# A change to a kernel

A Trainium2 kernel in raw Bass for eight cores. Each change is traced through the code before it is run; then its result is given, and at the end why.

## The inputs

From the reference program:

~~~python
kernel_name = 'mk_xattn_ffn_d2_seqx_r8_0dd54a'
~~~

The reference program's inputs, by name, type and shape, before any split over the cores:

~~~text
x: float32 [8, 256, 256]
ctx_2048: float32 [8, 64, 256]
L0_xattn_ln_w: float32 [256]
L0_xattn_ln_b: float32 [256]
L0_xattn_wq: float32 [2048, 256]
L0_xattn_wq_scale: float32 []
L0_xattn_q_in_scale: float32 [256]
L0_xattn_wqx: float32 [2048, 256]
L0_xattn_wqx_scale: float32 []
L0_xattn_qx_in_scale: float32 [256]
L0_xattn_wk: float32 [1024, 256]
L0_xattn_wk_scale: float32 []
L0_xattn_k_in_scale: float32 [256]
L0_xattn_wv: float32 [1024, 256]
L0_xattn_wv_scale: float32 []
L0_xattn_v_in_scale: float32 [256]
L0_xattn_w_kv_x: float32 [2048, 256]
L0_xattn_qln_w: float32 [128]
L0_xattn_qln_b: float32 [128]
L0_xattn_kln_w: float32 [128]
L0_xattn_kln_b: float32 [128]
L0_xattn_qxln_w: float32 [128]
L0_xattn_qxln_b: float32 [128]
L0_xattn_kxln_w: float32 [128]
L0_xattn_kxln_b: float32 [128]
L0_xattn_wproj: float32 [256, 4096]
L0_xattn_proj_w_scale: float32 []
L0_xattn_proj_in_scale: float32 []
L0_xattn_proj_smooth: float32 [4096]
L0_ffn_expert_bias: float32 [8]
L0_ffn_gate_w: float32 [8, 256]
L0_ffn_w1: float32 [8, 128, 256]
L0_ffn_w2: float32 [8, 256, 128]
L0_ffn_w3: float32 [8, 128, 256]
L0_ffn_sw1: float32 [128, 256]
L0_ffn_sw2: float32 [256, 128]
L0_ffn_sw3: float32 [128, 256]
L1_xattn_wq: float32 [256, 256]
L1_xattn_bq: float32 [256]
L1_xattn_wkv: float32 [512, 256]
L1_xattn_bkv: float32 [512]
L1_xattn_wp: float32 [256, 256]
L1_xattn_bp: float32 [256]
L1_ffn_select_weight: float32 [8, 256, 8]
L1_ffn_select_mean_diff: float32 [8, 256]
L1_ffn_imp_center: float32 [8]
L1_ffn_imp_slope: float32 [8]
L1_ffn_lora_update: float32 [8, 256, 8]
L1_ffn_lora_degen: float32 [8, 256, 8]
L1_ffn_bias_w: float32 [8, 256]
L1_ffn_debias_w: float32 [8, 256]
~~~

## The kernel

This version passes the check below. Parts that the changes do not touch are left out, as marked.

~~~python
import concourse.bass as bass
from concourse import mybir
from contextlib import ExitStack
import numpy as np
F32 = mybir.dt.float32
F32R = mybir.dt.float32r
BF16 = mybir.dt.bfloat16
F16 = mybir.dt.float16
U16 = mybir.dt.uint16
U32 = mybir.dt.uint32
ALU = mybir.AluOpType
ACT = mybir.ActivationFunctionType
AX = mybir.AxisListType
CORES = 8
B, S, SC, D, HD = 1, 256, 64, 256, 128
G, NH = 8, 16
KT = D // 128
TT = S // 128
NG = G * HD
EPS = 1e-5
FP8_MAX = 448.0
HEAD_SCALE = 1.0 / float(np.sqrt(HD))
Q_IN, QX_IN, K_IN, V_IN = range(4)
# ... lines 24 to 29 left out
        self.engine, self.semaphore, self.count = engine, semaphore, 0
    def tick(self, instruction):
        self.count += 1
        return instruction.then_inc(self.semaphore, 1)
    def settle(self):
        self.engine.wait_ge(self.semaphore, self.count)
# ... lines 36 to 38 left out
def keep_busy(nc, bank, ident, products):
    for _ in range(products):
        nc.tensor.matmul(bank[:, 0:128], ident[:], ident[:], start=True, stop=True)
def spread(column, shape):
    return column.unsqueeze(2).to_broadcast(shape)
class Programs:
    def __init__(self, sync, gpsimd, scalar, vector, tensor):
        self.sync, self.gpsimd, self.scalar, self.vector, self.tensor = sync, gpsimd, scalar, vector, tensor
def attention_layer0(nc, sem, sb, early_sb, ps, P, work, w_q, xs_parts, x, ctxT, x1, x1_ready, ident, minus_half,
                     kT_done, q_done, qT_ready):
    PROJECTED_LATER, CAT_SLOTS = 3, 4
    STEPS = range(-2, NH + PROJECTED_LATER)
    KINDS = (K_IN, Q_IN, QX_IN, V_IN)
    K_BANKS, CK_BANK, V_BANK, CV_BANKS = ((2, 3), (6, 7)), 4, 5, (5, 4)
    CHUNK = 512
    HALF_G = CHUNK // HD
    w_out = sb("w_out", [128, 2 * NH, D], BF16)
    params = sb("params", [128, PARAMS])
    vin = params[:, 0:KT * 6].rearrange("p (t n) -> p t n", t=KT)
# ... lines 58 to 60 left out
    in_scale = sb("in_scale", [128, 4, KT])
    in_affine = sb("in_affine", [128, 4, KT, 2])
# ... lines 63 to 68 left out
    xs_hi, xs_lo = xs_parts[:, 0], xs_parts[:, 1]
    k_rstd = sb("k_rstd", [128, 2, TT, HALF_G])
    k_shift = sb("k_shift", [128, 2, HALF_G])
    kx_var = sb("kx_var", [2 * SC, HALF_G])
    kx_rstd = sb("kx_rstd", [2 * SC, HALF_G])
    kx_shift = sb("kx_shift", [2 * SC, HALF_G])
    kxT = sb("kxT", [128, HALF_G, 2, SC])
    vx = sb("vx", [2 * SC, NG])
    q_stats = sb("q_stats", [128, TT, 4, 3])
# ... lines 78 to 80 left out
    p = sb("p", [128, 2, TT, S])
# ... lines 82 to 84 left out
    pT = sb("pT", [128, 2, TT, S])
    pxT = sb("pxT", [TT * SC, 2, S])
    y = sb("y", [128, 2, 2 * S], BF16)
    clipped = sb("clipped", [128, 2, 2 * S], F16)
    cat = sb("cat", [128, CAT_SLOTS, 2, S], F16)
    kT, v, qT = (work[:, i * G * S:(i + 1) * G * S] for i in range(3))
    q_work = work[:, 3 * G * S:3 * G * S + 3 * TT * 4 * HD].rearrange("p (a t n) -> p a t n", a=3, t=TT)
    q_raw, q_norm = q_work[:, 0:2], q_work[:, 2]
    kT = kT.rearrange("p (g s) -> p g s", g=G)
# ... lines 94 to 98 left out
    y_in = early_sb("y_in", [128, 4, KT * S], BF16)
    clipped_in = early_sb("clipped_in", [128, 2, KT * S], F16)
    xq = early_sb("xq", [128, 2, KT, S], F16)
    k_stats = early_sb("k_stats", [128, 2, TT, HALF_G, 3])
    k_var = early_sb("k_var", [128, 2, TT, HALF_G])
    k_norm = early_sb("k_norm", [128, TT, NG])
    kx_stats = early_sb("kx_stats", [2 * SC, HALF_G, 3])
    kx_norm = early_sb("kx_norm", [2 * SC, CHUNK])
    ps_q, ps_s = ps[:, 0:2], ps[:, 2:4]
    ps_pxT = ps[:, 4, 0:128]
# ... lines 109 to 115 stand in the diff
    (params_in, ctx_in, w_kx_in, w_vx_in, w_k0_in, w_k1_in, w_v0_in, w_v1_in, w_out_in, x_in, consts_ready,
     scales_ready, exp_warmed, blocks_zeroed) = semaphores(
# ... lines 118 to 125 stand in the diff
                                      "kT0_ready kT1_ready v_done v0_ready v1_ready")
    (kx_done, kx_var_ready, kx_rstd_ready, kx_shift_ready, kx_norm_ready, kxT_done, kxT_ready, vx_done,
     vx_ready) = semaphores("kx_done kx_var_ready kx_rstd_ready kx_shift_ready kx_norm_ready kxT_done kxT_ready "
                            "vx_done vx_ready")
    (q_raw_ready, q_var_ready, q_rstd_ready, q_shift_ready, q_norm0_ready, q_norm1_ready, qT_done) = semaphores(
        "q_raw_ready q_var_ready q_rstd_ready q_shift_ready q_norm0_ready q_norm1_ready qT_done")
    (scores_done, top_ready, exp_ready, p_ready, pT_done, pT_ready, pv_done, y_ready, cat_ready,
     out_done) = semaphores("scores_done top_ready exp_ready p_ready pT_done pT_ready pv_done y_ready cat_ready out_done")
    dve_order, pool_order = semaphores("dve_order pool_order")
    def head(i):
        return 0 <= i < NH
    def scored(step):
        return {-2: 0, -1: -1}.get(step, step + 1)
    def group_at(step, ahead):
        g, odd = divmod(step + ahead, 2)
        return g if not odd and 0 <= g < G else None
    def raws_done(g):
        return TT * g
    def sync(sp):
        sp.dma_start(x[:], P["x"][0].rearrange("(p t) d -> p t d", p=128)).then_inc(x_in, 16)
        sp.dma_start(params[:], P["params"]).then_inc(params_in, 16)
        sp.dma_start(ctxT[:].rearrange("p t a s -> p (t a s)"), P["ctxT"]).then_inc(ctx_in, 16)
        for which, loaded in enumerate((w_kx_in, w_vx_in)):
            for half in range(2):
                sp.dma_start(w_kvx[:, which, half].rearrange("p t n -> p (t n)"), P["w_kvx"][which, half]
                             ).then_inc(loaded, 16)
    def gpsimd(pool, beside):
        pool_ticks = Ticks(pool, pool_order)
        tick, settle = pool_ticks.tick, pool_ticks.settle
        def keys_or_values_in(which, half, loaded):
            nc.gpsimd.dma_start(w_kv[:, which, half].rearrange("p t n -> p (t n)"), P["w_kv"][which, half]
                                ).then_inc(loaded, 16)
        def queries_in(g):
            nc.gpsimd.dma_start(w_q[:, g].rearrange("p t n -> p (t n)"), P["w_q"][g]).then_inc(w_q_in[g], 16)
        def output_in():
            nc.gpsimd.dma_start(w_out[:].rearrange("p c n -> p (c n)"), P["w_out"]).then_inc(w_out_in, 16)
        def power(var, out, var_ready, value, ready):
            pool.wait_ge(var_ready, value)
            rows, columns = out.shape
            nc.gpsimd.tensor_tensor(out, var, minus_half[0:rows, 0:columns], ALU.pow).then_inc(ready, 1)
# ... lines 166 to 172 left out
        def queries_normalised(g):
            pool.wait_ge(q_shift_ready, g + 1)
            wait(pool, qT_done, 2 * g)
            for j in range(4):
                cols = slice(j * HD, (j + 1) * HD)
                last = nc.gpsimd.tensor_scalar(q_norm[:, 0, cols], q_raw[:, g % 2, 0, cols], q_rstd[:, 0, j:j + 1],
                                               q_shift[:, j:j + 1], ALU.mult, ALU.add)
            last.then_inc(q_norm0_ready, 1)
        nc.gpsimd.memset(minus_half[:], -0.5).then_inc(consts_ready, 1)
        tick(nc.gpsimd.memset(ident[:], 0.0))
        keys_or_values_in(0, 0, w_k0_in)
        settle()
        nc.gpsimd.affine_select(out=ident[:], in_=ident[:], compare_op=ALU.not_equal, fill=1.0, base=0,
# ... lines 186 to 189 left out
        power(mv[:, :, 1], rstd[:], x_var_ready, 1, x_rstd_ready)
# ... lines 191 to 198 left out
        power(kx_var[:], kx_rstd[:], kx_var_ready, 1, kx_rstd_ready)
        keys_power(1)
        for g in range(4, G):
            queries_in(g)
        for n in STEPS:
            if (g := group_at(n, 4)) is not None:
                queries_power(g)
            if (g := group_at(n, 4)) is not None:
                queries_normalised(g)
# ... lines 208 to 220 stand in the diff
        def context_normalised():
            act.wait_ge(kx_shift_ready, 1)
            act.wait_ge(kx_rstd_ready, 1)
            for j in range(HALF_G):
                cols = slice(j * HD, (j + 1) * HD)
                last = nc.scalar.activation(kx_norm[:, cols], ps_kx[:, cols], ACT.Identity, scale=kx_rstd[:, j:j + 1],
                                            bias=kx_shift[:, j:j + 1])
            last.then_inc(kx_norm_ready, 1)
        def context_values_out(c):
            act.wait_ge(vx_done, c + 1)
            nc.scalar.activation(vx[:, c * CHUNK:(c + 1) * CHUNK], ps[:, CV_BANKS[c]], ACT.Copy
                                 ).then_inc(vx_ready, 1)
        def keys_normalised(half):
            act.wait_ge(k_shift_ready, half + 1)
            for j in range(HALF_G):
                at = half * CHUNK + j * HD
                last = nc.scalar.activation(k_norm[:, 0, at:at + HD], ps[:, K_BANKS[half][0], j * HD:(j + 1) * HD],
                                            ACT.Identity, scale=k_rstd[:, half, 0, j:j + 1],
                                            bias=k_shift[:, half, j:j + 1])
            last.then_inc(k_norm0_ready, 1)
        def keys_out(half):
            act.wait_ge(kT_done, 2 * half + 1)
            first = half * HALF_G
            nc.scalar.activation(kT[:, first:first + 2].rearrange("p g s -> p (g s)"), ps[:, K_BANKS[half][0]],
                                 ACT.Identity, scale=vec[:, 2:3], bias=vec[:, 3:4]).then_inc(kT0_ready, 1)
        def values_out(half):
            act.wait_ge(v_done, 2 * half + 1)
            nc.scalar.activation(v[:, 0, half * CHUNK:(half + 1) * CHUNK], ps[:, V_BANK], ACT.Copy
                                 ).then_inc(v0_ready, 1)
        def first_queries_normalised():
            act.wait_ge(q_shift_ready, 1)
            for j in range(4):
                cols = slice(j * HD, (j + 1) * HD)
                last = nc.scalar.activation(q_norm[:, 0, cols], ps_q[:, 0, cols], ACT.Identity,
                                            scale=q_rstd[:, 0, j:j + 1], bias=q_shift[:, j:j + 1])
            last.then_inc(q_norm0_ready, 1)
        def first_queries_out():
            act.wait_ge(qT_done, 1)
            nc.scalar.activation(qT[:, 0, 0, :], ps_q[:, 0, :], ACT.Identity, scale=q_affine[:, 0, 0:1],
                                 bias=q_affine[:, 0, 1:2]).then_inc(qT_ready, 1)
        def queries_raw(g):
            for t in range(TT):
                act.wait_ge(q_done, TT * g + t + 1)
                wait(act, (q_norm0_ready, q_norm1_ready)[t], g - 1)
                nc.scalar.activation(q_raw[:, g % 2, t, :], ps_q[:, t, :], ACT.Copy).then_inc(q_raw_ready, 1)
        def queries_out(g):
            for kind in range(2):
                act.wait_ge(qT_done, 2 * g + kind + 1)
                wait(act, scores_done, TT * (2 * g - 2))
                nc.scalar.activation(qT[:, g % 2, kind, :], ps_q[:, kind, :], ACT.Identity,
                                     scale=q_affine[:, kind, 0:1], bias=q_affine[:, kind, 1:2]).then_inc(qT_ready, 1)
        def exponentials(i):
            s = i % 2
            wait(act, pT_done, i - 1)
            for t in range(TT):
                act.wait_ge(top_ready, TT * i + t + 1)
                nc.scalar.activation(p[:, s, t], ps_s[:, t, 0:S], ACT.Exp, bias=top[:, s, t, 0:1],
                                     accum_out=total[:, s, t, 0:1])
                nc.scalar.activation(px[:, s, t], ps_s[:, t, S:S + SC], ACT.Exp, bias=top[:, s, t, 1:2],
# ... lines 280 to 288 left out
        def over_smooth(i):
            act.wait_ge(pv_done, i + 1)
            wait(act, cat_ready, i - 1)
            for part in range(2):
                c = part * NH + i
                last = nc.scalar.activation(y[:, i % 2, part * S:(part + 1) * S], ps_o[i][:, part, :], ACT.Copy,
# ... lines 295 to 297 left out
        nc.scalar.activation(exp_warm[:], minus_half[:, 0:1], ACT.Exp).then_inc(exp_warmed, 1)
        act.wait_ge(affine_ready, 1)
        act.wait_ge(zT_done, 1)
        input_scaled(0)
        input_scaled(1)
        act.wait_ge(scales_ready, 1)
# ... lines 304 to 328 stand in the diff
            if n >= 0 and head(scored(n)):
                exponentials(scored(n))
            if n == 0:
                act.wait_ge(blocks_zeroed, 1)
            if n == NH - 1:
# ... lines 334 to 339 left out
    def vector(dve, beside):
        ticks = Ticks(dve, dve_order)
        tick, settle = ticks.tick, ticks.settle
        def input_parameters():
            for kind in range(4):
                tick(nc.vector.tensor_scalar(inv_in[:, kind, :], vin[:, :, 2 + kind], FP8_SHIFT, None, ALU.mult))
# ... lines 346 to 348 left out
            for i, kind in enumerate(KINDS):
                last = nc.vector.tensor_tensor(in_affine[:, kind], vin[:, :, 0:2],
                                               spread(inv_in[:, kind], [128, KT, 2]), ALU.mult)
            last.then_inc(affine_ready, 1)
        def parameters():
            for kind in range(4):
                tick(nc.vector.tensor_scalar(in_scale[:, kind, :], vin[:, :, 2 + kind], sca[:, kind:kind + 1], FP8_SHIFT,
# ... lines 356 to 360 left out
            for kind in range(2):
                tick(nc.vector.tensor_scalar(q_affine[:, kind, :], vec[:, 4 * kind:4 * kind + 2], HEAD_SCALE, None,
                                             ALU.mult))
            settle()
            nc.vector.tensor_copy(in_scale[:, 0, 0:1], in_scale[:, 0, 0:1]).then_inc(scales_ready, 1)
        def statistics(src):
# ... lines 367 to 372 left out
            nc.vector.tensor_scalar(mv[:, :, 1], mv[:, :, 1], 1.0 + EPS, EPS * EPS, ALU.mult, ALU.add
                                    ).then_inc(x_var_ready, 1)
        def normalised():
            dve.wait_ge(x_rstd_ready, 1)
            for t in range(TT):
                last = nc.vector.tensor_scalar(z[:, t, :], x[:, t, :], mv[:, t, 0:1], rstd[:, t:t + 1],
                                               ALU.subtract, ALU.mult)
            last.then_inc(z_ready, 1)
        def fp8_rounded(values, clipped, out):
            tick(nc.vector.tensor_scalar(clipped, values, FP8_TOP, -FP8_TOP, ALU.min, ALU.max))
# ... lines 383 to 388 stand in the diff
            fp8_rounded(y_in[:, i], clipped_in[:, i % 2], xq[:, i % 2].rearrange("p k s -> p (k s)")
# ... lines 390 to 395 stand in the diff
                    in1=xs_hi[:, KINDS[i], kt, :].bitcast(F32), op0=ALU.mult, op1=ALU.subtract)
            last.then_inc(xs_ready, 1)
        def pair_statistics(stats, src):
            tick(nc.vector.bn_stats(stats.rearrange("p a n -> p (a n)"), src.rearrange("p (a f) -> p f a", a=2)))
# ... lines 400 to 410 stand in the diff
            dve.wait_ge(k_rstd_ready, half + 1)
            nc.vector.scalar_tensor_tensor(out=k_shift[:, half], in0=k_stats[:, half, 0, :, 1], scalar=-1.0,
                                           in1=k_rstd[:, half, 0], op0=ALU.mult, op1=ALU.mult
                                           ).then_inc(k_shift_ready, 1)
        def keys_normalised(half):
            for j in range(HALF_G):
                at = half * CHUNK + j * HD
                last = nc.vector.tensor_scalar(k_norm[:, 1, at:at + HD], ps[:, K_BANKS[half][1], j * HD:(j + 1) * HD],
                                               k_stats[:, half, 1, j, 1:2], k_rstd[:, half, 1, j:j + 1], ALU.subtract,
                                               ALU.mult)
            last.then_inc(k_norm1_ready, 1)
        def keys_out(half):
            dve.wait_ge(kT_done, 2 * half + 2)
            first = half * HALF_G + 2
            nc.vector.tensor_scalar(kT[:, first:first + 2].rearrange("p g s -> p (g s)"), ps[:, K_BANKS[half][1]],
                                    vec[:, 2:3], vec[:, 3:4], ALU.mult, ALU.add).then_inc(kT1_ready, 1)
        def values_out(half):
            dve.wait_ge(v_done, 2 * half + 2)
            nc.vector.tensor_copy(v[:, 1, half * CHUNK:(half + 1) * CHUNK], ps[:, V_BANK]).then_inc(v1_ready, 1)
        def context_statistics():
            dve.wait_ge(kx_done, 1)
            for j in range(0, HALF_G, 2):
                pair_statistics(kx_stats[:, j:j + 2], ps_kx[:, j * HD:(j + 2) * HD])
            variances(kx_var[:], kx_stats[:, :, 2], kx_var_ready)
        def context_shifts():
            dve.wait_ge(kx_rstd_ready, 1)
            nc.vector.scalar_tensor_tensor(out=kx_shift[:], in0=kx_stats[:, :, 1], scalar=-1.0, in1=kx_rstd[:],
                                           op0=ALU.mult, op1=ALU.mult).then_inc(kx_shift_ready, 1)
        def context_keys_out():
# ... lines 440 to 450 stand in the diff
                last = nc.vector.tensor_scalar(q_norm[:, 1, cols], ps_q[:, 1, cols], q_stats[:, 1, j, 1:2],
                                               q_rstd[:, 1, j:j + 1], ALU.subtract, ALU.mult)
            last.then_inc(q_norm1_ready, 1)
        def first_queries_out():
            dve.wait_ge(qT_done, 2)
            nc.vector.tensor_scalar(qT[:, 0, 1, :], ps_q[:, 1, :], q_affine[:, 1, 0:1], q_affine[:, 1, 1:2], ALU.mult,
                                    ALU.add).then_inc(qT_ready, 1)
        def query_statistics(g):
            for t in range(TT):
                dve.wait_ge(q_raw_ready, raws_done(g - 1) + t + 1)
                wait(dve, q_norm1_ready, g)
                for j in range(0, 4, 2):
                    pair_statistics(q_stats[:, t, j:j + 2], q_raw[:, g % 2, t, j * HD:(j + 2) * HD])
        def query_variances():
            variances(q_var[:], q_stats[:, :, :, 2], q_var_ready)
        def query_shifts(g):
            dve.wait_ge(q_rstd_ready, g + 1)
            wait(dve, q_norm0_ready, g)
            nc.vector.scalar_tensor_tensor(out=q_shift[:], in0=q_stats[:, 0, :, 1], scalar=-1.0, in1=q_rstd[:, 0, :],
                                           op0=ALU.mult, op1=ALU.mult).then_inc(q_shift_ready, 1)
        def queries_normalised(g):
            wait(dve, qT_done, 2 * g)
            for j in range(4):
                cols = slice(j * HD, (j + 1) * HD)
                last = nc.vector.tensor_scalar(q_norm[:, 1, cols], q_raw[:, g % 2, 1, cols], q_stats[:, 1, j, 1:2],
                                               q_rstd[:, 1, j:j + 1], ALU.subtract, ALU.mult)
            last.then_inc(q_norm1_ready, 1)
        def tops(i):
            s = i % 2
            for t in range(TT):
                dve.wait_ge(scores_done, TT * i + t + 1)
                nc.vector.tensor_reduce(top[:, s, t, 0:1], ps_s[:, t, 0:S], AX.X, ALU.max, negate=True)
                nc.vector.tensor_reduce(top[:, s, t, 1:2], ps_s[:, t, S:S + SC], AX.X, ALU.max, negate=True
# ... lines 484 to 499 left out
        def result(t):
            dve.wait_ge(out_done, NH)
            nc.vector.scalar_tensor_tensor(out=x1[:, t], in0=ps_out[:, t], scalar=out_scale[:, 0:1], in1=x[:, t],
                                           op0=ALU.mult, op1=ALU.add).then_inc(x1_ready, 1)
        dve.wait_ge(x_in, 16)
        statistics(x)
        dve.wait_ge(params_in, 16)
# ... lines 507 to 546 stand in the diff
                queries_normalised(1)
            if head(n - 2):
                output_rounded(n - 2)
            if (g := group_at(n, 5)) is not None:
                query_statistics(g)
            if n >= 0 and head(scored(n)):
                probabilities(scored(n))
            if (g := group_at(n, 4)) is not None and g != 1:
                query_shifts(g)
                queries_normalised(g)
            beside(n)
        return result
# ... lines 559 to 569 stand in the diff
            rows = slice(t * 128, (t + 1) * 128)
            for kt in range(KT):
                for n, part in enumerate((xs_hi, xs_lo)):
                    last = nc.tensor.matmul(out, part[:, kind, kt, rows], w[:, kt], start=kt + n == 0,
                                            stop=kt + n == KT)
            if done:
                last.then_inc(done, 1)
        def context_keys():
            pe.wait_ge(ctx_in, 16)
            pe.wait_ge(w_kx_in, 32)
            for kt in range(KT):
                for c in range(2):
                    last = nc.tensor.matmul(ps[c * SC:(c + 1) * SC, CK_BANK], ctxT[:, kt, 0],
                                            w_kvx[:, 0, c, kt], start=kt == 0, stop=kt == KT - 1,
                                            skip_group_check=True)
            last.then_inc(kx_done, 1)
        def context_keys_transposed():
            pe.wait_ge(kx_norm_ready, 1)
            for j in range(HALF_G):
                last = nc.tensor.transpose(ps[:, CK_BANK, j * 2 * SC:(j + 1) * 2 * SC],
                                           kx_norm[:, j * HD:(j + 1) * HD], ident[:])
            last.then_inc(kxT_done, 1)
        def context_values(c):
            pe.wait_ge((v1_ready, kxT_ready)[c], (2, 1)[c])
            pe.wait_ge(w_vx_in, 32)
            for kt in range(KT):
                last = nc.tensor.matmul(ps[:, CV_BANKS[c]], ctxT[:, kt].rearrange("p a s -> p (a s)"),
                                        w_kvx[:, 1, c, kt], start=kt == 0, stop=kt == KT - 1)
            last.then_inc(vx_done, 1)
        def keys(half):
            pe.wait_ge((w_k0_in, w_k1_in)[half], 16)
            pe.wait_ge(xs_ready, KINDS.index(K_IN) + 1)
            for t in range(TT):
                linear(ps[:, K_BANKS[half][t]], K_IN, t, w_kv[:, 0, half], k_done)
        def keys_transposed(half):
            pe.wait_ge(k_norm0_ready, half + 1)
            pe.wait_ge(k_norm1_ready, half + 1)
            for i in range(2):
# ... lines 608 to 612 left out
                last.then_inc(kT_done, 1)
        def values(t, half):
            pe.wait_ge((w_v0_in, w_v1_in)[half], 16)
            pe.wait_ge(xs_ready, KINDS.index(V_IN) + 1)
            if t:
                pe.wait_ge(v0_ready, half + 1)
            elif half:
                pe.wait_ge(v1_ready, half)
            linear(ps[:, V_BANK], V_IN, t, w_kv[:, 1, half], v_done)
        def queries(g):
            pe.wait_ge(w_q_in[g], 16)
            wait(pe, q_raw_ready, raws_done(g - 1))
            wait(pe, qT_ready, 2 if g == 1 else 2 * g - 2)
            places = [(n, t) for t in range(TT) for n in range(2)]
            for n, t in places if g else sorted(places):
                kind, cols = (Q_IN, QX_IN)[n], slice(n * 2 * HD, (n + 1) * 2 * HD)
                pe.wait_ge(xs_ready, KINDS.index(kind) + 1)
                linear(ps_q[:, t, cols], kind, t, w_q[:, g, :, cols], q_done if n else None)
# ... lines 631 to 642 left out
        def scores(i):
            g, s = divmod(i, 2)
            pe.wait_ge(qT_ready, 2 * g + 2)
            if i == 0:
                for ready in (kT0_ready, kT1_ready):
                    pe.wait_ge(ready, 1)
                pe.wait_ge(kxT_ready, 1)
            for t in range(TT):
# ... lines 651 to 653 left out
                nc.tensor.matmul(ps_s[:, t, S:S + SC], qT[:, g % 2, 1, rows], kxT[:, g % HALF_G, g // HALF_G], start=True, stop=True
                                 ).then_inc(scores_done, 1)
        def probabilities_transposed(i):
            s = i % 2
            wait(pe, pT_ready, i)
            if i == 0:
                pe.wait_ge(vx_ready, 2)
            for t in range(TT):
                pe.wait_ge(p_ready, TT * i + t + 1)
                rows = slice(t * 128, (t + 1) * 128)
                for k in range(TT):
                    nc.tensor.transpose(ps_pT[:, k, rows], p[:, s, t, k * 128:(k + 1) * 128], ident[:])
            nc.tensor.transpose(ps_pxT, px[:, s].rearrange("p t s -> p (t s)"), ident[:]).then_inc(pT_done, 1)
        def values_weighted(i):
            g, s = divmod(i, 2)
            cols = slice(g * HD, (g + 1) * HD)
# ... lines 670 to 672 left out
            if i == 0:
                for ready in (v0_ready, v1_ready, kT0_ready, kT1_ready):
# ... lines 675 to 678 left out
        def projected(i):
            pe.wait_ge(cat_ready, i + 1)
            if i == 0:
                pe.wait_ge(w_out_in, 16)
            for part in range(2):
                for t in range(TT):
                    last = nc.tensor.matmul(ps_out[:, t, :], cat[:, i % CAT_SLOTS, part, t * 128:(t + 1) * 128],
                                            w_out[:, part * NH + i, :], start=i + part + t == 0,
# ... lines 687 to 711 stand in the diff
                probabilities_transposed(n)
                values_weighted(n - 1)
                values_weighted(n)
            else:
                if head(n - 1) and n < NH:
                    values_weighted(n - 1)
                if head(n):
                    probabilities_transposed(n)
            if head(n - PROJECTED_LATER):
# ... lines 721 to 727 stand in the diff
def row_tile_layers(nc, sem, sb, ps, P, work, w_q, xs_parts, ctx2T, x1, x1_ready, ident, minus_half, freed, freed_at,
                    queries_done, queries_done_at, queries_left, queries_left_at, out, out_stored):
    E, HID = 8, 128
    NE = E + 1
    UNITS = TT * NE
# ... lines 733 to 751 left out
    p, pT = (work[:, i * TT * H * SC:(i + 1) * TT * H * SC] for i in range(2))
    p = p.rearrange("p (t n) -> p t n", t=TT)
    pT = pT.rearrange("p (t j s) -> p t j s", t=TT, j=PAIRS)
    z, x2, centered, rows, twice, kept, x2_biased, scaled, zT, rowsT = (
        work[:, 2 * TT * H * SC + i * TT * D:2 * TT * H * SC + (i + 1) * TT * D] for i in range(10))
# ... lines 757 to 782 left out
    half = sb("half", [128, TT, NE])
# ... lines 784 to 806 left out
    values = sb("values", [128, D])
# ... lines 808 to 842 left out
    def semaphores(prefix, names):
        return [sem(prefix + name) for name in names.split()]
    (moe_in, a1_in, f1_in, consts_ready, masks_made, w_whole_ready, diag_ready, own_ready, kk_done, kk_ready, vv_done,
     wT_done, wT_ready, scales_done, wp_scale_ready, bq_over_ready, k_blocks_ready, v_blocks_ready,
     late_order) = semaphores(
        "late_", "moe_in a1_in f1_in consts_ready masks_made w_whole_ready diag_ready own_ready kk_done kk_ready vv_done "
        "wT_done wT_ready scales_done wp_scale_ready bq_over_ready k_blocks_ready v_blocks_ready order")
    (m_var_ready, m_rstd_ready, z_ready, zT_done, zT_ready, logits_done, m_exp_ready, chosen_ready, up_high_in,
     up_low_ready, zT_high_ready, zT_low_ready, up_done, th_ready,
     h_ready, hT_done, hT_ready, down_done, x2_ready) = semaphores(
# ... lines 853 to 855 left out
    (a_var_ready, a_rstd_ready, whole_ready, wholeT_done, xT_ready, q_done, qT_ready, scores_done, shifted_ready,
     a_exp_ready, pT_done, pT_ready, o_done, o_whole_ready, oT_done, oqT_ready, out_done, biased_ready,
     x3_ready) = semaphores(
        "a1_", "var_ready rstd_ready whole_ready wholeT_done xT_ready q_done qT_ready scores_done shifted_ready "
        "exp_ready pT_done pT_ready o_done o_whole_ready oT_done oqT_ready out_done biased_ready x3_ready")
    (f_var_ready, f_rstd_ready, rows_ready, rowsT_done, rowsT_ready, zz_ready, dots_done, norm_ready, sq_ready,
     arg_ready, f_exp_ready, f_chosen_ready, cT_done, cT_ready, back_done, twice_ready, result_ready) = semaphores(
# ... lines 863 to 876 left out
    def sync(sp):
# ... lines 878 to 893 left out
        for t in range(TT):
            sp.wait_ge(result_ready, t + 1)
            sp.dma_start(out.rearrange("(p t) d -> p t d", p=128)[:, t], scaled[:, t]).then_inc(out_stored, 16)
        sp.wait_ge(out_stored, 16 * TT)
    def gpsimd(pool):
# ... lines 899 to 931 left out
        def biased(t):
            pool.wait_ge(x2_ready, t + 1)
            pool.wait_ge(a1_in, A1_IN)
            nc.gpsimd.tensor_tensor(x2_biased[:, t], x2[:, t], bp_rows[:], ALU.add).then_inc(biased_ready, 1)
        def twice_kept(t):
            pool.wait_ge(rows_ready, t + 1)
            nc.gpsimd.tensor_tensor(twice[:, t], x3[:, t], rows[:, t], ALU.add).then_inc(twice_ready, 1)
# ... lines 939 to 945 left out
        def up_highs():
            pool.wait_ge(queries_done, TT * UP_HIGH_GROUPS)
            nc.gpsimd.dma_start(all_up_high, P["up"]).then_inc(up_high_in, 16)
# ... lines 949 to 961 left out
    def scalar(act):
# ... lines 963 to 966 left out
        def keys_out():
            act.wait_ge(kk_done, 1)
            act.wait_ge(a1_in, A1_IN)
            for ot in range(OT):
                last = nc.scalar.activation(keysT[:, ot], ps[:, KK_BANK, ot * SC:(ot + 1) * SC], ACT.Identity,
                                            bias=bk[:, ot:ot + 1])
            last.then_inc(kk_ready, 1)
# ... lines 974 to 976 left out
        def rows_out(t):
            act.wait_ge(zT_done, t + 1)
# ... lines 979 to 1002 left out
        def queries_out(t):
            act.wait_ge(q_done, t + 1)
# ... lines 1005 to 1007 left out
            last.then_inc(qT_ready, 1)
# ... lines 1009 to 1033 left out
        def chosen_out():
            act.wait_ge(cT_done, 1)
            nc.scalar.activation(chosenT[:], ps[0:BACK, TURN_BANKS[0], 0:S], ACT.Copy).then_inc(cT_ready, 1)
# ... lines 1037 to 1077 left out
    def vector(dve):
        ticks = Ticks(dve, late_order)
        tick, settle = ticks.tick, ticks.settle
# ... lines 1081 to 1133 left out
        def variance_ready(layer, t, ready):
            settle()
            nc.vector.tensor_scalar(mv[:, layer, t, 1:2], mv[:, layer, t, 1:2], EPS, None, ALU.add).then_inc(ready, 1)
# ... lines 1137 to 1144 left out
        def experts_statistics(t):
            dve.wait_ge(x1_ready, t + 1)
# ... lines 1147 to 1187 left out
        def experts_added(t):
            dve.wait_ge(down_done, NE * (t + 1))
            nc.vector.tensor_tensor(x2[:, t], ps[:, SUM_BANKS[t], 0:D], x1[:, t], ALU.add).then_inc(x2_ready, 1)
# ... lines 1191 to 1240 left out
        def attention_added(t):
            dve.wait_ge(biased_ready, t + 1)
            settle()
            nc.vector.tensor_tensor(x3[:, t], scaled[:, t], x2_biased[:, t], ALU.add).then_inc(x3_ready, 1)
# ... lines 1245 to 1373 left out
    def tensor(pe):
# ... lines 1375 to 1400 left out
        def scales_along_rows():
            pe.wait_ge(diag_ready, 1)
            pe.wait_ge(consts_ready, 8)
            pe.wait_ge(x1_ready, TT)
# ... lines 1405 to 1410 left out
        def rows_transposed(t):
            pe.wait_ge(z_ready, t + 1)
# ... lines 1413 to 1434 left out
        def hidden_transposed(u):
            pe.wait_ge(h_ready, u + 1)
            wait(pe, hT_ready, u)
            nc.tensor.transpose(ps[:, HT_BANK, 0:128], h[:, u % 2], ident[:]).then_inc(hT_done, 1)
# ... lines 1439 to 1451 left out
        def queries(t):
            pe.wait_ge(xT_ready, t + 1)
            pe.wait_ge(bq_over_ready, 1)
            for ot in range(OT):
                cols = slice(ot * 128, (ot + 1) * 128)
                into = ps[:, CHAIN_BANKS[t], cols]
                for kt in range(KT):
                    nc.tensor.matmul(into, wT[:, 0, kt, cols], xT[:, t, kt], start=kt == 0, stop=False)
                last = nc.tensor.matmul(into, bq_over[:, cols], inv_row[:, t], start=False, stop=True)
            last.then_inc(q_done, 1)
        def scores(t, ot):
            pe.wait_ge(qT_ready, t + 1)
# ... lines 1464 to 1585 left out
def megakernel(nc, P, out):
    sem = nc.alloc_semaphore
    out_stored = sem("out_stored")
    with nc.cleanup_on_exit(), ExitStack() as kept:
        def kept_sb(name, shape, dt=F32):
            return kept.enter_context(nc.sbuf_tensor(name, shape, dt))
        x, x1 = kept_sb("x", [128, TT, D]), kept_sb("x1", [128, TT, D])
        ctxT = kept_sb("ctxT", [128, KT, 2, SC])
        ident = kept_sb("ident", [128, 128])
        minus_half = kept_sb("minus_half", [128, TT * G])
        work = kept_sb("work", [128, 3 * G * S + 3 * TT * 4 * HD])
        ps = kept.enter_context(nc.psum_tensor("ps", [128, 8, 512], F32))
        w_q = kept_sb("w_q", [128, G, KT, 4 * HD], F32R)
        xs_parts = kept_sb("xs_parts", [128, 2, 4, KT, S], F32R)
        x1_ready, kT_done, q_done, qT_ready = (
            sem(name) for name in ("x1_ready", "a0_kT_done", "a0_q_done", "a0_qT_ready"))
        with ExitStack() as early:
            def sb(name, shape, dt=F32):
                return kept.enter_context(nc.sbuf_tensor("a0_" + name, shape, dt))
            def early_sb(name, shape, dt=F32):
                return early.enter_context(nc.sbuf_tensor("a0_" + name, shape, dt))
            attention0 = attention_layer0(nc, sem, sb, early_sb, ps, P, work, w_q, xs_parts, x, ctxT, x1, x1_ready, ident,
                                          minus_half, kT_done, q_done, qT_ready)
        def late_sb(name, shape, dt=F32):
            return kept.enter_context(nc.sbuf_tensor("late_" + name, shape, dt))
        late = row_tile_layers(nc, sem, late_sb, ps, P, work, w_q, xs_parts, ctxT, x1, x1_ready, ident, minus_half, kT_done,
                               2 * TT, q_done, TT * G, qT_ready, 2 * G, out[0], out_stored)
        block = kept.enter_context(nc.Block())
        @block.sync
        def _(sp):
            attention0.sync(sp)
            late.sync(sp)
        @block.gpsimd
        def _(pool):
            beside, layers = late.gpsimd(pool)
            attention0.gpsimd(pool, beside)
            layers()
        @block.scalar
        def _(act):
            beside, layers = late.scalar(act)
# ... lines 1626 to 1628 left out
        def _(dve):
            beside, layers = late.vector(dve)
# ... lines 1631 to 1633 left out
        def _(pe):
            beside, layers = late.tensor(pe)
            attention0.tensor(pe, beside)
            layers()
def kernel(**inputs):
# ... lines 1639 to 1690 left out
    P = {name[3:]: nc.dram_tensor(name, a.shape, F32, kind="ExternalInput").ap() for name, a in cores[0].items()}
# ... lines 1692 to 1695 left out
~~~

## The check

Each version is built for the chip and then run in the instruction-level simulator with its race detector on. The run must end, and the outputs must be finite and agree with the reference within bounds. A version can fail by a data race, a semaphore race, a deadlock, NaN or inf, wrong values, a read of memory that it has not written, or a refusal by the build. The simulator fills memory that was never written with NaN and refuses most reads of bytes that still belong to an earlier tile. The race detector takes semaphore waits and drains, with what follows from them, as order. Queue order serves between TensorE's matmuls and transposes, except in the row-tile case below; on another engine it does not order a compute instruction's write after an earlier compute instruction's read, whatever the distance. It also counts as data races, when nothing orders them, two engines on one PSUM bank and 32-partition quadrant, reads included; two matmuls from different row tiles of one tiling mode into one bank and quadrant; and two Pool instructions in which different Q7 cores both read or both write the same 16 partitions, the cores being counted from each operand's start partition. A wait on an engine's compute instruction covers its earlier compute instructions. Most reads of SBUF or PSUM bytes last written under another tensor's name are refused, padding included.

## Change 1, to the kernel above

~~~diff
--- before.py
+++ after.py
@@ -109,7 +109,7 @@
     ps_pT = ps[:, 5].rearrange("p (k s) -> p k s", k=TT)
     ps_o = [ps[:, b].rearrange("p (i s) -> p i s", i=2) for b in (*[6] * (NH - 1), 2)]
     ps_out = ps[:, 7].rearrange("p (t d) -> p t d", t=TT)
-    ps_zT = ps[:, 5].rearrange("p (k s) -> p k s", k=KT)
+    ps_zT = [ps[:, b, 0:S] for b in (5, 4)]
     ps_kx = ps[0:2 * SC, CK_BANK]
     def semaphores(names):
         return [sem("a0_" + name) for name in names.split()]
@@ -118,8 +118,8 @@
         "params_in ctx_in w_kx_in w_vx_in w_k0_in w_k1_in w_v0_in w_v1_in w_out_in x_in consts_ready scales_ready "
         "exp_warmed blocks_zeroed")
     w_q_in = [sem(f"a0_w_q{g}_in") for g in range(G)]
-    (x_var_ready, x_rstd_ready, z_ready, zT_done, affine_ready, y_in_ready, xq_ready, xs_hi_ready,
-     xs_ready) = semaphores("x_var_ready x_rstd_ready z_ready zT_done affine_ready y_in_ready xq_ready xs_hi_ready "
+    (x_var_ready, x_rstd_ready, z_ready, zT_done, affine_ready, y_in_ready, y_half_ready, xq_ready, xs_hi_ready,
+     xs_ready) = semaphores("x_var_ready x_rstd_ready z_ready zT_done affine_ready y_in_ready y_half_ready xq_ready xs_hi_ready "
                             "xs_ready")
     (k_done, k_var_ready, k_rstd_ready, k_shift_ready, k_norm0_ready, k_norm1_ready, kT0_ready, kT1_ready, v_done,
      v0_ready, v1_ready) = semaphores("k_done k_var_ready k_rstd_ready k_shift_ready k_norm0_ready k_norm1_ready "
@@ -208,13 +208,15 @@
             beside(n)
     def scalar(act, beside):
         def input_scaled(i):
-            for kt in range(KT):
-                last = nc.scalar.activation(y_in[:, i, kt * S:(kt + 1) * S], ps_zT[:, kt, :], ACT.Identity,
+            for kt in range(KT if i else 1):
+                if kt:
+                    act.wait_ge(y_half_ready, 1)
+                last = nc.scalar.activation(y_in[:, i, kt * S:(kt + 1) * S], ps_zT[kt], ACT.Identity,
                                             scale=in_affine[:, KINDS[i], kt, 0:1], bias=in_affine[:, KINDS[i], kt, 1:2])
             last.then_inc(y_in_ready, 1)
         def input_high(i):
             act.wait_ge(xq_ready, i + 1)
-            for kt in range(KT):
+            for kt in range(KT if i else 1):
                 last = nc.scalar.activation(xs_hi[:, KINDS[i], kt, :], xq[:, i % 2, kt, :], ACT.Copy,
                                             scale=in_scale[:, KINDS[i], kt:kt + 1])
             last.then_inc(xs_hi_ready, 1)
@@ -304,25 +306,27 @@
         input_high(0)
         input_scaled(2)
         input_high(1)
+        input_high(2)
         input_scaled(3)
-        input_high(2)
         input_high(3)
         keys_normalised(0)
-        keys_out(0)
         values_out(0)
         first_queries_normalised()
+        keys_out(0)
         context_normalised()
         first_queries_out()
         values_out(1)
         for n in STEPS:
             if n == -2:
                 exponentials(0)
+                keys_normalised(1)
                 queries_raw(1)
-                keys_normalised(1)
-                for c in range(2):
-                    context_values_out(c)
                 keys_out(1)
-            if (g := group_at(n, 5)) is not None:
+                context_values_out(0)
+            if n == -1:
+                queries_raw(2)
+                context_values_out(1)
+            if (g := group_at(n, 5)) is not None and n >= 0:
                 queries_raw(g)
             if g := group_at(n, 2):
                 queries_out(g)
@@ -383,6 +387,18 @@
             settle()
             return nc.vector.tensor_scalar(out.bitcast(U16), clipped.bitcast(U16), FP8_TIES, FP8_TIES, ALU.add,
                                            ALU.subtract)
+        def first_input_scaled():
+            dve.wait_ge(affine_ready, 1)
+            dve.wait_ge(zT_done, 1)
+            kind, kt = KINDS[0], 1
+            nc.vector.tensor_scalar(y_in[:, 0, kt * S:(kt + 1) * S], ps_zT[kt], in_affine[:, kind, kt, 0:1],
+                                    in_affine[:, kind, kt, 1:2], ALU.mult, ALU.add).then_inc(y_half_ready, 1)
+            dve.wait_ge(y_half_ready, 1)
+        def first_input_high():
+            dve.wait_ge(xq_ready, 1)
+            kind, kt = KINDS[0], 1
+            tick(nc.vector.tensor_scalar(xs_hi[:, kind, kt, :], xq[:, 0, kt, :], in_scale[:, kind, kt:kt + 1], None,
+                                         ALU.mult))
         def input_rounded(i):
             dve.wait_ge(y_in_ready, i + 1)
             wait(dve, xs_ready, i - 1)
@@ -390,6 +406,8 @@
                         ).then_inc(xq_ready, 1)
         def input_low(i):
             dve.wait_ge(xs_hi_ready, i + 1)
+            if i == 0:
+                settle()
             for kt in range(KT):
                 last = nc.vector.scalar_tensor_tensor(
                     out=xs_lo[:, KINDS[i], kt, :], in0=xq[:, i % 2, kt, :], scalar=in_scale[:, KINDS[i], kt:kt + 1],
@@ -400,11 +418,11 @@
         def variances(var, stats, ready):
             settle()
             nc.vector.tensor_scalar(var, stats, 1.0 / HD, EPS, ALU.mult, ALU.add).then_inc(ready, 1)
-        def key_statistics(half):
-            for t in range(TT):
-                dve.wait_ge(k_done, 2 * half + t + 1)
-                for j in range(0, HALF_G, 2):
-                    pair_statistics(k_stats[:, half, t, j:j + 2], ps[:, K_BANKS[half][t], j * HD:(j + 2) * HD])
+        def key_statistics(half, t):
+            dve.wait_ge(k_done, 2 * half + t + 1)
+            for j in range(0, HALF_G, 2):
+                pair_statistics(k_stats[:, half, t, j:j + 2], ps[:, K_BANKS[half][t], j * HD:(j + 2) * HD])
+        def key_variances(half):
             variances(k_var[:, half].rearrange("p t g -> p (t g)"),
                       k_stats[:, half].rearrange("p t g n -> p (t g) n")[:, :, 2], k_var_ready)
         def key_shifts(half):
@@ -440,11 +458,10 @@
             dve.wait_ge(kxT_done, 1)
             nc.vector.tensor_scalar(kxT[:].rearrange("p g a s -> p (g a s)"), ps[:, CK_BANK], vec[:, 6:7], vec[:, 7:8],
                                     ALU.mult, ALU.add).then_inc(kxT_ready, 1)
-        def first_query_statistics():
-            for t in range(TT):
-                dve.wait_ge(q_done, t + 1)
-                for j in range(0, 4, 2):
-                    pair_statistics(q_stats[:, t, j:j + 2], ps_q[:, t, j * HD:(j + 2) * HD])
+        def first_query_statistics(t):
+            dve.wait_ge(q_done, t + 1)
+            for j in range(0, 4, 2):
+                pair_statistics(q_stats[:, t, j:j + 2], ps_q[:, t, j * HD:(j + 2) * HD])
         def first_queries_normalised():
             for j in range(4):
                 cols = slice(j * HD, (j + 1) * HD)
@@ -507,40 +524,47 @@
         input_parameters()
         normalised()
         parameters()
+        first_input_scaled()
         input_rounded(0)
+        first_input_high()
         input_rounded(1)
         input_low(0)
         input_rounded(2)
         input_low(1)
+        key_statistics(0, 0)
         input_low(2)
         input_rounded(3)
-        key_statistics(0)
-        first_query_statistics()
+        key_statistics(0, 1)
+        key_variances(0)
+        first_query_statistics(0)
+        input_low(3)
+        key_shifts(0)
+        first_query_statistics(1)
         query_variances()
-        key_shifts(0)
+        keys_normalised(0)
         context_statistics()
-        keys_normalised(0)
-        input_low(3)
         query_shifts(0)
         first_queries_normalised()
+        context_shifts()
         keys_out(0)
-        context_shifts()
+        values_out(0)
         first_queries_out()
-        values_out(0)
         context_keys_out()
-        key_statistics(1)
-        values_out(1)
-        key_shifts(1)
-        keys_normalised(1)
+        for t in range(TT):
+            key_statistics(1, t)
+        key_variances(1)
         for n in STEPS:
             if head(scored(n)):
                 tops(scored(n))
             if (g := group_at(n, 4)) is not None and g != 1:
                 query_variances()
             if n == -2:
+                key_shifts(1)
                 probabilities(0)
+                keys_normalised(1)
                 query_statistics(1)
                 query_variances()
+                values_out(1)
                 keys_out(1)
             if n == -1:
                 query_shifts(1)
@@ -559,11 +583,11 @@
     def tensor(pe, beside):
         def rows_transposed():
             pe.wait_ge(consts_ready, 2)
-            keep_busy(nc, ps[:, 0], ident, 18)
+            keep_busy(nc, ps[:, 0], ident, 11)
             pe.wait_ge(z_ready, 1)
             for t in range(TT):
                 for kt in range(KT):
-                    last = nc.tensor.transpose(ps_zT[:, kt, t * 128:(t + 1) * 128], z[:, t, kt * 128:(kt + 1) * 128],
+                    last = nc.tensor.transpose(ps_zT[kt][:, t * 128:(t + 1) * 128], z[:, t, kt * 128:(kt + 1) * 128],
                                                ident[:])
             last.then_inc(zT_done, 1)
         def linear(out, kind, t, w, done):
@@ -687,25 +711,26 @@
                                             stop=i == NH - 1 and part == 1, skip_group_check=True)
             last.then_inc(out_done, 1)
         rows_transposed()
-        keep_busy(nc, ps[:, 0], ident, 28)
+        keep_busy(nc, ps[:, 0], ident, 13)
         keys(0)
         queries(0)
         context_keys()
+        values(0, 0)
         keys(1)
-        values(0, 0)
         keys_transposed(0)
         values(1, 0)
         queries_transposed(0)
         context_keys_transposed()
         values(0, 1)
-        values(1, 1)
         for n in STEPS:
             if n == -2:
                 scores(0)
                 queries(1)
-                for c in range(2):
-                    context_values(c)
+                values(1, 1)
                 keys_transposed(1)
+                context_values(0)
+                queries(2)
+                context_values(1)
             if n >= 0 and head(scored(n)):
                 scores(scored(n))
             if n == NH - 1:
@@ -721,7 +746,7 @@
                 projected(n - PROJECTED_LATER)
             if g := group_at(n, 3):
                 queries_transposed(g)
-            if (g := group_at(n, 6)) is not None:
+            if (g := group_at(n, 6)) is not None and n >= 0:
                 queries(g)
             beside(n)
     return Programs(sync=sync, gpsimd=gpsimd, scalar=scalar, vector=vector, tensor=tensor)
~~~

### Trace

1. The hunks, in order.
 - `ps_zT` goes from bank 5 alone to banks (5, 4), one per `kt`.
 - Semaphore `y_half_ready` is added.
 - ACT `input_scaled(0)` and `input_high(0)` keep only `kt` 0. `input_scaled(i)` for i>0 waits `y_half_ready` before `kt` 1.
 - ACT order: `input_high(2)` moves ahead of `input_scaled(3)`; `keys_out(0)`, `keys_normalised(1)`, `context_values_out` and `queries_raw(2)` move.
 - DVE gains `first_input_scaled` and `first_input_high` (`y_in[:, 0]`, `xs_hi` kind 2, `kt` 1), and `input_low(0)` gains a `settle()`.
 - The statistics functions are split by `t`, and the DVE prologue and step -2 are reordered.
 - PE: the `keep_busy` counts change, transposes write `ps_zT[kt]`, `values(0, 0)` moves ahead of `keys(1)`, `values(1, 1)` and `queries(2)` move into step -2.

2. Banks come from `K_BANKS, CK_BANK, V_BANK, CV_BANKS = ((2, 3), (6, 7)), 4, 5, (5, 4)`. Thus context keys use bank 4 and values use bank 5. `ps_zT[0]` is 256 fp32 of bank 5, and `ps_zT[1]` is 256 fp32 of bank 4. Bank 4 is a new home for zT, so its next writer needs examination.

3. New DVE operands. `first_input_scaled` reads PSUM bank 4 and writes bf16 SBUF with two [128,1] SBUF scalars; VectorE may read PSUM and has one tensor input here. It waits `affine_ready` and `zT_done`. ACT's `input_scaled(0)` at that time reads only bank 5. ACT first reaches bank 4 in `input_scaled(1)`, after `act.wait_ge(y_half_ready, 1)`. Do ACT and DVE collide in bank 4? That wait closes it.

4. Does `input_rounded(0)` see both halves? It waits `y_in_ready` 1 for ACT's half, and DVE itself has waited `y_half_ready` 1 for the other. Both are covered, as the Trainium skill's VectorE page demands for a same-engine read after write.

5. `first_input_high` waits `xq_ready` 1, reads `in_scale[:, 2, 1:2]` (settled in `parameters`), writes `xs_hi` kind 2 `kt` 1 and ticks. `input_low(0)` waits `xs_hi_ready` 1 for `kt` 0 and settles for `kt` 1. `input_rounded(2)` reuses `xq` slot 0 after `xs_ready` 1, which is incremented by a later DVE instruction than `first_input_high`. No gap remains.

6. The ordering of the four kinds. `KINDS` is K, Q, QX, V, at indices 0 to 3. ACT runs:
 - `input_high(0)`, `input_scaled(2)`, `input_high(1)`, `input_high(2)`, `input_scaled(3)`, `input_high(3)`.
 DVE runs rounded 0, rounded 1, low 0, rounded 2, low 1, `key_statistics(0, 0)`, low 2, rounded 3. For i=2, `input_high(2)` needs `xq_ready` 3, which needs `y_in_ready` 3 from `input_scaled(2)`, already issued. Rounded 3 needs `y_in_ready` 4 from `input_scaled(3)`, which follows `input_high(2)`. There is no cycle: `key_statistics(0, 0)` needs `k_done` 1, and `keys(0)` needs only `xs_ready` 1 and its weights.

7. Who next writes bank 4, and after what? On PE the order is `rows_transposed`, `keep_busy` (bank 0), `keys(0)` (banks 2, 3), `queries(0)` (banks 0, 1), then `context_keys()`, whose matmuls write `ps[c * SC:(c + 1) * SC, CK_BANK]`: partitions 0-63 and 64-127 of bank 4, columns 0-511. Its own waits are `pe.wait_ge(ctx_in, 16)` and `pe.wait_ge(w_kx_in, 32)`, both for loads issued by sync without any wait on compute.

8. The earlier PE waits: `keys(0)` waits `xs_ready` 1; `queries(0)` waits `xs_ready` 2 for `Q_IN` and 3 for `QX_IN`. The highest value PE holds on entering `context_keys` is `xs_ready` 3. `input_low(2)` gives that after waiting `xs_hi_ready` 3, which is `input_high(2)` on ACT.

9. Is the last zT read ordered before that? `input_scaled(3)` reads `ps_zT[1]`, all 128 partitions of bank 4, columns 0-255. In the new ACT order it stands after `input_high(2)`, so `xs_hi_ready` 3 does not cover it. Its own increment is `y_in_ready` 4, whose reader is `input_rounded(3)`, placed after `input_low(2)` on DVE; that leads to `xs_ready` 4. PE waits for 4 only in `values(0, 0)`, which is after `context_keys()`. The weight waits `w_q_in[0]` and `w_k0_in` are for loads issued from Pool; the issue site of `queries_in(0)` is left out, but no printed wait carries `y_in_ready` 4 into it.

10. Could another path order them? `q_raw_ready` and `qT_ready` waits in `queries(0)` have non-positive targets. `zT_done` and `z_ready` point the other way. Nothing printed makes PE wait for `input_scaled(3)`. The ACT read and PE write touch the same bytes and the same bank and quadrants. The PSUM page of the Trainium skill says a TensorE write and a ScalarE read on one bank and quadrant must be kept apart by a semaphore. In the old code bank 4 did not hold zT, so `context_keys` needed no such wait. Had `input_scaled(3)` stayed before `input_high(2)`, `xs_ready` 3 would have covered it. This is a fault.

11. Bank 5. `values(0, 0)` waits `xs_ready` 4, hence `xs_hi_ready` 4, hence `input_scaled(3)`. Bank 5's zT half is safe. `values(1, 1)` waits `v0_ready` 2; `context_values(0)` waits `v1_ready` 2 before taking bank 5; `context_values(1)` waits `kxT_ready` 1 before taking bank 4. These close.

12. Query statistics split. With g=0 the sorted order is (0,0), (0,1), (1,0), (1,1), so `q_done` 1 means bank 0 is finished while PE fills bank 1. DVE reads bank 0 only then. It closes.

13. Step -2 progress. PE `scores(0)`, `queries(1)`, `values(1, 1)`, `keys_transposed(1)`: the last needs `k_norm0_ready` 2 and `k_norm1_ready` 2. ACT `keys_normalised(1)` follows `exponentials(0)` and needs `key_shifts(1)`, which DVE issues before `probabilities(0)`. DVE `values_out(1)` needs `v_done` 4, which PE gives before `context_values(0)`. `queries(2)` needs `q_raw_ready` 2, from ACT's `queries_raw(1)`. No cycle shows. Pool's early power order lies in left-out lines, so whether `key_shifts(0)` before `query_variances()` meets it cannot be read directly; keys come before queries in DVE's variance order in both versions.

14. Ranking: the step 10 fault holds on every schedule as a missing order, even if the ACT read usually finishes long before PE arrives at `context_keys`. Values would then stay right, but a detector that counts only semaphore order should report the pair. The forecast is a data race on PSUM bank 4 between `input_scaled(3)` on ACT and `context_keys` on PE.

Verdict before the run: it fails with a data race (chance of passing: 6 in 100).

### Result

The version failed with a data race.

~~~text
PsumBankConflict: PSUM bank conflict (core 0): PE WRITE(ps) and the earlier Activation READ(ps) both use PSUM bank 4, partitions 0-31, and nothing orders them: the earlier instruction is Activation instruction #13 and engine PE is only synchronized with Activation instructions through #11.
Prior Instruction I-244 : ACT Activation wait:S[a0_y_half_ready]>=1 out=[dt.bfloat16@a0_y_in_set+1792:[[2048, 128], [1, 256]]] in=[dt.float32@ps_set+2048:[[4096, 128], [1, 256]], dt.float32@a0_in_affine_set+15:[[16, 128], [1, 1]], dt.float32@a0_in_affine_set+14:[[16, 128], [1, 1]], 0] func=ActivationFunctionType.Identity  update:S[a0_y_in_ready]++1
Current Instruction I-1810 :  PE Matmult wait:S[a0_w_kx_in]>=32 out=[dt.float32@ps_set+2048:[[4096, 64], [1, 512]]] in=[dt.float32@a0_w_kvx_set:[[4096, 128], [1, 512]], dt.float32@ctxT_set:[[256, 128], [1, 64]]] start_tensor_calc=True stop_tensor_calc=False tile_size=(128, 64) tile_position=(0, 0) 
~~~

## Trying a fix

Steps 9 and 10 found it. Activation #13 is `input_scaled(3)` at `kt` 1 (`ps_zT[1]`, `a0_y_in` offset 1792); #11 ends `input_high(2)`, all that `xs_ready` 3 covers. `context_keys` must wait for `y_in_ready` 4 itself, which keeps the new ACT order.

~~~diff
--- before.py
+++ after.py
@@ -600,4 +600,5 @@
                 last.then_inc(done, 1)
         def context_keys():
+            pe.wait_ge(y_in_ready, 4)
             pe.wait_ge(ctx_in, 16)
             pe.wait_ge(w_kx_in, 32)
~~~

`y_in_ready` reaches 4 only on `input_scaled(3)`, whose earlier `y_half_ready` waits also cover the DVE read of bank 4. Neither that instruction nor `input_high(2)` before it needs anything PE issues after `context_keys`; `key_statistics(0, 0)` needs only `k_done` 1. No cycle arises. The remaining risk is a second fault in the reordered step -2 or in the left-out Pool order, which the first report may have hidden. Chance of passing: 88 in 100.

The patched version failed with a data race.

~~~text
RaceCondition: Single-core race (core 0)
WRITE(late_gate_w) without proper synchronization with prior op WRITE(a0_w_kvx) that updates a0_w_vx_in to 16, but this WRITE only waited on a0_w_vx_in >= 0. Both are SDMA packets (numbered per (queue, engine) ring, over the whole run, in the order their producers registered them): prior is packets on HWDGE queue of SP (qSPDynamicHW) engines 0,1,2,3,4,5,6,7,8,9,10,11,12,13,14,15 (#5 on engine 0); current is packets on HWDGE queue of SP (qSPDynamicHW) engines 0,1,2,3,4,5,6,7,8,9,10,11,12,13,14,15 (#7 on engine 0): same ring (engine 0), but no packet from #5 up to (not including) #7 carries DMB  [cut]
[cut]
~~~

### A second try, on top of the first

The bank 4 report is gone; a fault it hid now shows. Counted from 0, SP's packets put x, params, ctx and two `w_kx_in` loads first; #5 is the first load counted by `a0_w_vx_in`, #7 the first late load. Both writes touch the same bytes, likely because `w_kvx` is an early tensor. The late layers get `kT_done` at `2 * TT` as `freed`, likely SP's guard. Previously both `context_values` calls, with `pe.wait_ge(w_vx_in, 32)`, preceded `keys_transposed(1)`. The change put them after it, so `kT_done` 4 covers neither the loads nor PE's reads of `w_kvx` and `ctxT`. The guard must name the last early reader: `vx_done` 2. That covers everything earlier on PE, `keys_transposed(1)` included, and keeps the new order. The message's end is cut.

~~~diff
--- before.py
+++ after.py
@@ -46,5 +46,5 @@
         self.sync, self.gpsimd, self.scalar, self.vector, self.tensor = sync, gpsimd, scalar, vector, tensor
 def attention_layer0(nc, sem, sb, early_sb, ps, P, work, w_q, xs_parts, x, ctxT, x1, x1_ready, ident, minus_half,
-                     kT_done, q_done, qT_ready):
+                     kT_done, q_done, qT_ready, vx_done):
     PROJECTED_LATER, CAT_SLOTS = 3, 4
     STEPS = range(-2, NH + PROJECTED_LATER)
@@ -125,7 +125,7 @@
      v0_ready, v1_ready) = semaphores("k_done k_var_ready k_rstd_ready k_shift_ready k_norm0_ready k_norm1_ready "
                                       "kT0_ready kT1_ready v_done v0_ready v1_ready")
-    (kx_done, kx_var_ready, kx_rstd_ready, kx_shift_ready, kx_norm_ready, kxT_done, kxT_ready, vx_done,
+    (kx_done, kx_var_ready, kx_rstd_ready, kx_shift_ready, kx_norm_ready, kxT_done, kxT_ready,
      vx_ready) = semaphores("kx_done kx_var_ready kx_rstd_ready kx_shift_ready kx_norm_ready kxT_done kxT_ready "
-                            "vx_done vx_ready")
+                            "vx_ready")
     (q_raw_ready, q_var_ready, q_rstd_ready, q_shift_ready, q_norm0_ready, q_norm1_ready, qT_done) = semaphores(
         "q_raw_ready q_var_ready q_rstd_ready q_shift_ready q_norm0_ready q_norm1_ready qT_done")
@@ -1624,6 +1624,6 @@
         w_q = kept_sb("w_q", [128, G, KT, 4 * HD], F32R)
         xs_parts = kept_sb("xs_parts", [128, 2, 4, KT, S], F32R)
-        x1_ready, kT_done, q_done, qT_ready = (
-            sem(name) for name in ("x1_ready", "a0_kT_done", "a0_q_done", "a0_qT_ready"))
+        x1_ready, kT_done, q_done, qT_ready, vx_done = (
+            sem(name) for name in ("x1_ready", "a0_kT_done", "a0_q_done", "a0_qT_ready", "a0_vx_done"))
         with ExitStack() as early:
             def sb(name, shape, dt=F32):
@@ -1632,9 +1632,9 @@
                 return early.enter_context(nc.sbuf_tensor("a0_" + name, shape, dt))
             attention0 = attention_layer0(nc, sem, sb, early_sb, ps, P, work, w_q, xs_parts, x, ctxT, x1, x1_ready, ident,
-                                          minus_half, kT_done, q_done, qT_ready)
+                                          minus_half, kT_done, q_done, qT_ready, vx_done)
         def late_sb(name, shape, dt=F32):
             return kept.enter_context(nc.sbuf_tensor("late_" + name, shape, dt))
-        late = row_tile_layers(nc, sem, late_sb, ps, P, work, w_q, xs_parts, ctxT, x1, x1_ready, ident, minus_half, kT_done,
-                               2 * TT, q_done, TT * G, qT_ready, 2 * G, out[0], out_stored)
+        late = row_tile_layers(nc, sem, late_sb, ps, P, work, w_q, xs_parts, ctxT, x1, x1_ready, ident, minus_half, vx_done,
+                               2, q_done, TT * G, qT_ready, 2 * G, out[0], out_stored)
         block = kept.enter_context(nc.Block())
         @block.sync
~~~

`context_values` increments `vx_done` once for each `c`, so 2 is its final count, reached after both reads of `w_kvx` and after `keys_transposed(1)`. The semaphore total is unchanged. Waiting later should make no cycle: `queries(2)` before `context_values(1)` needs only loads already issued and `queries_raw(1)`. The risk lies in the left-out uses of `freed`, which may assume more of `kT_done`, or in another lost order. Chance of passing: 85 in 100.

The patched version passed the check.

The run confirms that both waits together pass; it was not run on a chip. They cure two faults. `y_in_ready` 4 gives up overlap of `context_keys` with `input_scaled(3)`, `vx_done` 2 an earlier start of late loads. The second try guesses at left-out lines: that the late loads on SP wait for `freed`, and that `w_kvx` is an early tensor. "PE's reads of `w_kvx` and `ctxT`": `kT_done` 4 covers those of `context_keys`, and with them the ctx and `w_kx_in` loads; it misses `context_values` and the `w_vx_in` loads. "needs only loads already issued and `queries_raw(1)`": `queries(2)` also waits for `qT_ready` 2 and `xs_ready`.

## Why change 1 failed

Before TensorE writes a PSUM bank and quadrant that other engines have read, its waits, with what follows from them, must cover each such engine's last read, as placed in that engine's queue. The Trainium skill's PSUM page has a TensorE write against a ScalarE read on one bank and quadrant raise `PSUM_COLLISION`. A chip is exposed whenever the two overlap (not run).

The second fault follows the same rule in SBUF: memory handed to later layers needs an order that covers its last early uses. PE's queue order had made the last `kT_done` increment stand for `context_values` too, with their `pe.wait_ge(w_vx_in, 32)`. Once `keys_transposed(1)` moved ahead of them, the count stayed at 4 but no longer meant that those loads had landed or been read. Two DMAs from one issuing queue do not order their writes. That the late load waits for `freed` rests on left-out lines, though the run with `vx_done` in its place bears it out.

The trace in hindsight. The forecast was right, by the real cause. Step 9 decided it, with steps 7 and 8 supplying the next writer and the bound `xs_ready` 3.

Step 1 is false in "`values(1, 1)` and `queries(2)` move into step -2" as to `queries(2)`: `group_at(-2, 6)` is already 2, so it only moved earlier within that step. Step 9 is false in "PE waits for 4 only in `values(0, 0)`": each of the four `values` calls waits for `xs_ready` 4, and `values(0, 0)` is the first.

The result settles steps 9 and 10. The trace missed the second fault: step 13 follows step -2 for progress, but no step asks what `kT_done` 4, handed to the late layers as `freed`, still covers after the reordering. Step 13 also left Pool's early power order to left-out lines; the patched version ran to its end, so that order makes no deadlock there.

To carry over. When a change moves a PSUM buffer into another bank or reorders its readers, find the bank's next TensorE writer and check that what it has waited for, directly or through other waits, covers each engine's last read in the new queue order. Do the same for each count that hands memory to later layers: after a reordering, the same value may stand for less.
